# Six windowed-attention layers applied twice, with a middle block between

A Trainium2 kernel in raw Bass, and a series of changes to it. Each change is traced through the code, then its result is given.

The kernel keeps 2048 tokens of width 128 on chip and runs a stack of six layers twice, with another block in between. In each layer the attention works on 16 chunks of 128 tokens through a three-stage pipeline: step i projects chunk i (`do_a`), scores chunk i-1 (`do_b`) and finishes chunk i-2 (`do_c`), so a layer has steps 0 to 17. The feed-forward part `ffn` then works on four groups of 512 tokens. PE does the matmuls and transposes into the eight banks of `PS`, ACT copies them out and applies Exp and Gelu, DVE does softmax sums, norms and residual additions, pool multiplies rotations and probabilities, and SP issues the DMAs. Each engine runs its own stream, and counting semaphores order them; in step i `c(k)` stands for `first + i + k`, where `first` is the number of chunks in earlier layers.

## The inputs

The reference program's inputs, by name, type and shape:

~~~text
L0_attn_x: float32 [1, 2048, 128]
L0_attn_norm1_g: float32 [128]
L0_attn_norm1_b: float32 [128]
L0_attn_qkv_w: float32 [384, 128]
L0_attn_proj_w: float32 [128, 128]
L0_attn_proj_b: float32 [128]
L0_attn_norm2_g: float32 [128]
L0_attn_norm2_b: float32 [128]
L0_attn_fc1_w: float32 [512, 128]
L0_attn_fc1_b: float32 [512]
L0_attn_fc2_w: float32 [128, 512]
L0_attn_fc2_b: float32 [128]
L0_ffn_Wqkv: float32 [6, 128, 3072]
L0_ffn_q_scale: float32 [6, 64]
L0_ffn_k_scale: float32 [6, 64]
L0_ffn_Wo: float32 [6, 1024, 128]
L0_ffn_ln_g: float32 [6, 128]
L0_ffn_ln_b: float32 [6, 128]
L0_ffn_W1: float32 [6, 128, 682]
L0_ffn_b1: float32 [6, 682]
L0_ffn_W2: float32 [6, 341, 128]
L0_ffn_b2: float32 [6, 128]
~~~

## The kernel

This version passes the check below. Parts that the changes do not touch are left out, as marked.

~~~python
from contextlib import ExitStack
import numpy as np
import concourse.bass as bass
from concourse import mybir
F32 = mybir.dt.float32
BF16 = mybir.dt.bfloat16
I32 = mybir.dt.int32
ALU = mybir.AluOpType
ACT = mybir.ActivationFunctionType
AX = mybir.AxisListType
P = 128
NTOK = 2048
CH = 16
GT = 512
NG = NTOK // GT
DEPTH = 6
HEADS = 16
DH = 64
NP_ = HEADS // 2
WIN = 32
NW = P // WIN
DI = 341
FT = [(0, 114), (114, 114), (228, 113)]
MH = 8
EPS = 1e-5
QK_SCALE = 8.0
MASKED = -1.0e30
RSQRT_MAGIC = float(0x5F3759DF)
RAW, TQ, TK, SB, OB = 0, 2, 3, 4, 6
CEN, VAR, RB, HB, YB = 0, 1, 2, 3, 7
S_G, S_B, S_B2, S_B1A, S_B1G, NSMALL = 0, 1, 2, 3, 6, 9
M_G1, M_B1, M_PB, M_G2, M_B2, M_FC2B, M_FC1B, NMSMALL = 0, 1, 2, 3, 4, 5, 6, 10
def shape_constants():
# ... lines 34 to 41 left out
    rot = np.concatenate(
        [np.concatenate([cos, cos, -sin, sin], 1) * np.tile(s, 4) for s in (scale, 1.0 / scale)], 1)
    rot = rot.astype(np.float32).reshape(CH, P, 4 * DH).transpose(1, 0, 2)
    to_next = np.tile(base ** (P / (WIN // 2)), 4).astype(np.float32).reshape(P, 1)
    q, k = np.arange(P)[:, None] % WIN, np.arange(2 * WIN)[None, :]
# ... lines 47 to 51 left out
    return {
        "c_rot": np.ascontiguousarray(rot.reshape(P, CH * 4 * DH)),
        "c_next": to_next,
        "c_masks": np.ascontiguousarray(masks.reshape(P, 4 * WIN)),
# ... lines 56 to 59 left out
def build(nc, a, out):
    ctx = ExitStack()
    with ctx:
        def sb(name, shape, dt=F32):
            return ctx.enter_context(nc.sbuf_tensor(name, shape, dt))
        def sem(name):
            return ctx.enter_context(nc.semaphore(name))
        XR = sb("XR", [P, NTOK])
        XA = sb("XA", [P, NTOK + 1])
        XB = sb("XB", [P, NTOK + 1])
        ROT = sb("ROT", [P, CH, 4 * DH])
        NEXT = sb("NEXT", [P, 1])
        MASKF = sb("MASKF", [P, 2, 2 * WIN])
        MASK = sb("MASK", [P, 2, 2 * WIN], BF16)
        EYE = sb("EYE", [P, P])
        EYEB = sb("EYEB", [P, P], BF16)
        CENTER = sb("CENTER", [P, P])
        BLOCKS = sb("BLOCKS", [P, P])
        ONES = sb("ONES", [P, P])
        MEAN = sb("MEAN", [P, 1])
        WQKV = sb("WQKV", [P, 3 * HEADS * DH])
        WO = sb("WO", [P, NP_, P])
        QKS = sb("QKS", [P, 4 * DH])
        W1 = sb("W1", [P, 2 * DI])
        W2 = sb("W2", [P, 3, P])
        SMALL = sb("SMALL", [P, NSMALL])
        XS = sb("XS", [P, 2, P])
        RAWQK = sb("RAWQK", [P, 2, HEADS, DH])
        SQ = sb("SQ", [P, 2, HEADS, DH])
        SS = sb("SS", [P, 2 * HEADS])
        NX = sb("NX", [P, 2 * HEADS])
        NU = sb("NU", [P, 2 * HEADS])
        RN = sb("RN", [P, 2, HEADS])
        TAB = sb("TAB", [P, 4 * DH])
        QN = sb("QN", [P, 2, HEADS, DH])
        U = sb("U", [P, 2, HEADS, DH])
        V = sb("V", [P, 2, HEADS, DH])
        QT = sb("QT", [P, 2, NP_, P])
        KT = sb("KT", [P, 2, NP_, WIN + P])
        MX = sb("MX", [P, HEADS])
        SM = sb("SM", [P, 2, HEADS, 2 * WIN])
        SUM = sb("SUM", [P, 2, HEADS])
        PR = sb("PR", [P, HEADS, 2 * WIN])
        PT = sb("PT", [P, NP_, P])
        VS = sb("VS", [P, 2, HEADS * DH])
        V2 = sb("V2", [P, 2, NW, NP_ * DH])
        OT = sb("OT", [P, NP_, P])
        XF = sb("XF", [P, GT])
        D2 = QT[:, 0, 0:4, :].rearrange("p a b -> p (a b)")
        DG = QT[:, 0, 4:8, :].rearrange("p a b -> p (a b)")
        DIAG = QT[:, 1, 0:4, :].rearrange("p a b -> p (a b)")
# ... lines 111 to 114 left out
        XN = sb("XN", [P, 2, GT])
        gb_ = U[:, :, :, :].rearrange("p a b c -> p (a b c)")
        ht_ = V[:, :, :, :].rearrange("p a b c -> p (a b c)")
        GB = gb_.rearrange("p (i t) -> p i t", t=GT)
        HT = ht_.rearrange("p (i t) -> p i t", t=GT)
        XIO = QN[:, :, :, :].rearrange("p a b c -> p (a b c)").rearrange("p (c d) -> p c d", d=P)
        WQ_M = QKS[:, 0:P]
        WQM = sb("WQM", [P, P])
        WKVM = sb("WKVM", [P, 2 * P])
        PROJ = sb("PROJ", [P, P])
        FC1 = sb("FC1", [P, 4 * P])
        FC2 = sb("FC2", [P, 4, P])
        MSMALL = sb("MSMALL", [P, NMSMALL])
        QB = RAWQK[:, :, :, :].rearrange("p a b c -> p (a b c)")
        EL = SQ[:, 0, :, :].rearrange("p a b -> p (a b)")[:, 0:GT]
        K4 = SM[:, 0, :, :].rearrange("p a b -> p (a b)")[:, 0:GT].rearrange("p (j d) -> p j d", d=P)
        VX = sb("VX", [P, 4, P + 1])
        KVM = PR[:, 0:2, :].rearrange("p a b -> p (a b)")
        KSM = PR[:, 2:4, :].rearrange("p a b -> p (a b)")
        KS1 = sb("KS1", [P, 1])
        PS = ctx.enter_context(nc.psum_tensor("PS", [P, 8, 512], F32))
# ... lines 136 to 143 left out
        s_ready = sem("s_ready"); sm_ready = sem("sm_ready"); e_ready = sem("e_ready")
        rs_ready = sem("rs_ready"); p_ready = sem("p_ready")
        pt_ready = sem("pt_ready"); ptev = sem("ptev")
        v2_even = sem("v2_even"); v2_odd = sem("v2_odd")
        o_ready = sem("o_ready"); otev = sem("otev"); wo_ready = sem("wo_ready"); xb_ready = sem("xb_ready")
        xa_ready = sem("xa_ready")
        xf_ready = sem("xf_ready"); cen_ready = sem("cen_ready"); d2_ready = sem("d2_ready")
# ... lines 151 to 161 left out
        def lncount(inv):
            return 4 if inv == 0 else 4 + 4 * DEPTH + 12 + 4
        A_DMAS, F_DMAS, V2_DMAS = 3, 4, 16
        V2_INC = 16 * V2_DMAS
        def split(ap):
            return ap.rearrange("p (r j) d -> p r j d", r=2)
        def paired(ap):
            return ap.rearrange("p (j r) d -> p r j d", r=2)
        def per_dim(ap, n):
            return ap.unsqueeze(1).unsqueeze(1).broadcast_to([P, 2, NP_, n])
        def rep(ap, shape, axis):
            return ap.unsqueeze(axis).broadcast_to(shape)
        block = ctx.enter_context(nc.Block())
        def layers(eng, attn_step, attn_start, ffn, layer_end=None):
            def stack(inv):
                with eng.Fori(0, DEPTH) as lay:
                    first = eng.snap(lay * CH + inv * DEPTH * CH)
                    def counter(start):
                        kept = {}
                        def count(k):
                            if k not in kept:
                                kept[k] = eng.snap(start + k)
                            return kept[k]
                        return count
                    def v2count(pairs):
                        return eng.snap(lay * (CH // 2 * V2_INC) + (inv * DEPTH * CH // 2 + pairs) * V2_INC)
                    attn_start(inv, lay)
                    for i in (0, 1):
                        attn_step(i, i, counter(first + i), lambda k: v2count(k), True, i >= 1, False, i == 1)
                    with eng.Fori(0, CH // 2 - 1) as j:
                        at = eng.snap(first + j * 2)
                        c = counter(at + 2)
                        v2j = eng.snap(lay * (CH // 2 * V2_INC) + j * V2_INC + (inv * DEPTH * CH // 2) * V2_INC)
                        for p in (0, 1):
                            attn_step(p, eng.snap(j * 2 + (2 + p)), lambda k, p=p: c(k + p),
                                      lambda k: eng.snap(v2j + (k + 1) * V2_INC), True, True, True, False)
                    c = counter(first + CH)
                    v = lambda k: v2count(k + CH // 2)
                    attn_step(0, CH, c, v, False, True, True, False)
                    attn_step(1, CH + 1, lambda k: c(k + 1), v, False, False, True, False)
                    ffn(inv, lay)
            return stack
        @block.tensor
        def _(pe):
# ... lines 206 to 208 left out
            pe.wait_ge(x_in, 16)
            for c in range(CH):
                mm = pe.transpose(PS[:, c // 4, (c % 4) * P:(c % 4 + 1) * P], XIO[:, c, :], EYE[:, :])
                if c % 4 == 3:
                    mm.then_inc(xt_ready, 1)
            def ln_center(v, rhs, ready, value, prev=True):
                pe.wait_ge(ready, value)
                if prev:
                    pe.wait_ge(dg_ready, v)
                pe.matmul(PS[:, CEN, :], CENTER[:, :], rhs, start=True, stop=True).then_inc(cen_ready, 1)
            def ln_var(v, prev=True):
                pe.wait_ge(d2_ready, v + 1)
                if prev:
                    pe.wait_ge(r4_ready, v)
                for j in range(4):
                    mm = pe.matmul(PS[:, VAR, j:j + 1], D2[:, j * P:(j + 1) * P], MEAN[:, :], start=True, stop=True)
                mm.then_inc(var_ready, 1)
            def ln_spread(v, prev=True):
                pe.wait_ge(diag_ready, v + 1)
                if prev:
                    pe.wait_ge(ln_done, v)
                pe.matmul(PS[:, RB, :], ONES[:, :], DIAG, start=True, stop=True).then_inc(rb_ready, 1)
            def ln(v, rhs, ready, value):
                ln_center(v, rhs, ready, value)
                ln_var(v)
                ln_spread(v)
            def attn_start(inv, lay):
                pe.wait_ge(attn_w, pe.snap(lay * (16 * A_DMAS) + (inv * DEPTH + 1) * 16 * A_DMAS))
            def project(part, p, done):
                for b in range(2):
                    at = (2 * part + b) * 512
                    mm = pe.matmul(PS[:, RAW + b, :], XS[:, p, :], WQKV[:, at:at + 512], start=True, stop=True)
                mm.then_inc(done, 1)
            def turn(g, p, done):
                for qk in range(2):
                    for j in range(4):
                        pair = 4 * g + j
                        o = PS[:, TQ + qk, j * P:(j + 1) * P]
                        for src in (U, V):
                            mm = pe.matmul(o, src[:, qk, 2 * pair:2 * pair + 2, :].rearrange("p r d -> p (r d)"),
                                           EYE[:, :], is_transpose=True, start=(src is U), stop=(src is V),
                                           skip_group_check=True)
                mm.then_inc(done, 1)
            def step(p, i, c, v2, do_a, do_b, do_c, first):
                q = 1 - p
                if do_a:
                    pe.wait_ge(xs_ready, c(1))
                    if not isinstance(i, int) or i >= 1:
                        pe.wait_ge(v_evac, c(0))
                    project(0, p, raw_q)
                if do_b:
                    pe.wait_ge(u_ready, c(0))
                    pe.wait_ge(vv_ready, c(0))
                    if do_c:
                        pe.wait_ge(xb_ready, c(-2))
                    turn(0, q, t0_ready)
                if do_a:
                    pe.wait_ge(sq_q, c(1))
                    project(1, p, raw_k)
                if do_b:
                    pe.wait_ge(tev0, c(0))
                    turn(1, q, t1_ready)
                if do_a:
                    pe.wait_ge(sq_k, c(1))
                    project(2, p, raw_v)
                if do_b:
                    pe.wait_ge(tev1, c(0))
                    pe.wait_ge(halo_ready, c(0))
                    if do_c:
                        pe.wait_ge(sm_ready, c(-1))
                    for r in range(2):
                        pe.matmul(PS[:, SB + r, :], EYEB[:, :],
                                  rep(MASK[:, 1 if first else 0, :], [P, NP_, 2 * WIN], 1),
                                  start=True, stop=False, skip_group_check=True)
                    for j in range(NP_):
                        for w in range(NW):
                            for r in range(2):
                                mm = pe.matmul(PS[WIN * w:WIN * (w + 1), SB + r, j * 2 * WIN:(j + 1) * 2 * WIN],
                                               QT[DH * r:DH * (r + 1), q, j, WIN * w:WIN * (w + 1)],
                                               KT[DH * r:DH * (r + 1), q, j, WIN * w:WIN * (w + 2)],
                                               start=False, stop=True, skip_group_check=True)
                    mm.then_inc(s_ready, 1)
                if do_c:
                    pe.wait_ge(v2_odd if p else v2_even, v2(0))
                    pe.wait_ge(p_ready, c(-1))
                    if not do_b:
                        pe.wait_ge(xb_ready, c(-2))
                    for j in range(NP_):
                        mm = pe.matmul(PS[:, TQ + j // 4, (j % 4) * P:(j % 4 + 1) * P],
                                       PR[:, 2 * j:2 * j + 2, :].rearrange("p r k -> p (r k)"),
                                       EYE[:, :], is_transpose=True, start=True, stop=True,
                                       skip_group_check=True)
                    mm.then_inc(pt_ready, 1)
                    pe.wait_ge(init, 5)
                    pe.wait_ge(ptev, c(-1))
                    pe.wait_ge(otev, c(-2))
                    for j in range(NP_):
                        for w in range(NW):
                            for r in range(2):
                                half = DH * (j % 2)
                                at = (j // 2) * P + WIN * w
                                mm = pe.matmul(PS[half:half + DH, OB + r, at:at + WIN],
                                               V2[DH * r:DH * (r + 1), p, w, j * DH:(j + 1) * DH],
                                               PT[DH * r:DH * (r + 1), j, WIN * w:WIN * (w + 1)],
                                               start=True, stop=True, skip_group_check=True)
                    mm.then_inc(o_ready, 1)
                    pe.wait_ge(otev, c(-1))
                    for h in range(NP_):
                        mm = pe.matmul(PS[:, TQ, 0:P], WO[:, h, :], OT[:, h, :], start=(h == 0), stop=(h == NP_ - 1))
                    mm.then_inc(wo_ready, 1)
            def ffn(inv, lay):
                L = pe.snap(lay * 4 + (lncount(inv) + 0))
                G = pe.snap(lay * 4 + inv * DEPTH * 4)
                G3 = pe.snap(lay * 12 + inv * DEPTH * 12)
                pe.wait_ge(ffn_w, pe.snap(lay * (16 * F_DMAS) + (inv * DEPTH + 1) * 16 * F_DMAS))
                def xf(g):
                    return pe.snap(G + g + 1)
                ln_center(pe.snap(L + 0), XF[:, :], xf_ready, xf(0))
                ln_var(pe.snap(L + 0))
                ln_spread(pe.snap(L + 0))
                for g in range(NG):
                    more = g + 1 < NG
                    v = pe.snap(L + (g + 1))
                    if more:
                        ln_center(v, XF[:, :], xf_ready, xf(g + 1))
                    pe.wait_ge(ln_done, v)
                    for t in range(6):
                        gate, n = t < 3, t % 3
                        if t == 3 and more:
                            ln_var(v)
                        if g == 0 and t < 3:
                            pass
                        elif t in (1, 2):
                            pe.wait_ge(ht_ready, pe.snap(G3 + (3 * g - 3 + t)))
                        elif t == 0:
                            pe.wait_ge(gelu_ready, pe.snap(G3 + 3 * g))
                        elif t == 3:
                            pe.wait_ge(ht_ready, pe.snap(G3 + 3 * g))
                        else:
                            pe.wait_ge(gelu_ready, pe.snap(G3 + (3 * g + t - 3)))
                        at, rows = FT[n]
                        at += DI if gate else 0
                        pe.matmul(PS[0:rows, HB + (6 * g + t) % 4, :], W1[:, at:at + rows], XN[:, g % 2, :],
                                  start=True, stop=True).then_inc(h_ready, 1)
                    if more:
                        ln_spread(v)
                    pe.wait_ge(ht_ready, pe.snap(G3 + (3 * g + 3)))
                    if g > 0:
                        pe.wait_ge(xa_ready, pe.snap(G + (g + 4 + 4 * inv)))
                    for n, (_, rows) in enumerate(FT):
                        mm = pe.matmul(PS[:, YB, :], W2[0:rows, n, :], HT[0:rows, n, :], start=(n == 0), stop=(n == 2))
                    mm.then_inc(y_ready, 1)
            stack = layers(pe, step, attn_start, ffn)
            def norm_in(inv):
                for g in range(NG):
                    v = 0 if inv == 0 else lncount(1) - 4
                    ready, value = (xr_ready, NG) if inv == 0 else (xr_mid, NG)
                    r = XR[:, g * GT:(g + 1) * GT]
                    ln_center(v + g, r, ready, value, prev=v + g > 0)
                    ln_var(v + g, prev=v + g > 0)
                    ln_spread(v + g, prev=v + g > 0)
            norm_in(0)
            stack(0)
            pe.wait_ge(mid_w, 16 * 6)
            v0 = 4 + 4 * DEPTH
            for g in range(NG):
                ln(v0 + 2 * g, XR[:, g * GT:(g + 1) * GT], xr_half, NG)
# ... lines 376 to 389 left out
                for j in range(4):
                    mm = pe.matmul(PS[:, 7, 0:P + 1], K4[:, j, :], VX[:, j, :], start=(g == 0 and j == 0),
                                   stop=(g == NG - 1 and j == 3))
                mm.then_inc(kv_ready, 1)
            pe.wait_ge(kvm_ready, 1)
# ... lines 395 to 418 left out
            pe.wait_ge(xr_half, 2 * NG)
            for c in range(CH):
                mm = pe.transpose(PS[:, c // 4, (c % 4) * P:(c % 4 + 1) * P], XR[:, c * P:(c + 1) * P], EYE[:, :])
                if c % 4 == 3:
                    mm.then_inc(o_t, 1)
        @block.scalar
        def _(act):
            def ln(v, scale, prev=True):
                act.wait_ge(cen_ready, act.snap(v + 1) if not isinstance(v, int) else v + 1)
                act.activation(D2, PS[:, CEN, :], ACT.Square).then_inc(d2_ready, 1)
                if prev:
                    act.wait_ge(ln_done, v)
                act.activation(DG, PS[:, CEN, :], ACT.Copy, scale=scale).then_inc(dg_ready, 1)
# ... lines 432 to 437 left out
            def attn_start(inv, lay):
                act.wait_ge(init, 5)
                act.wait_ge(xa_ready, act.snap(lay * 4 + (inv * DEPTH * 4 + 4 + 4 * inv)))
            def step(p, i, c, v2, do_a, do_b, do_c, first):
                q = 1 - p
# ... lines 443 to 454 left out
                def evac(g, ready, done):
                    act.wait_ge(ready, c(0))
                    act.activation(QT[:, q, 4 * g:4 * g + 4, :], PS[:, TQ, :].rearrange("p (j t) -> p j t", t=P), ACT.Copy)
                    act.activation(KT[:, q, 4 * g:4 * g + 4, WIN:], PS[:, TK, :].rearrange("p (j t) -> p j t", t=P),
                                   ACT.Copy).then_inc(done, 1)
                if do_b:
                    evac(0, t0_ready, tev0)
                if do_a:
                    act.wait_ge(raw_k, c(1))
                    act.activation(RAWQK[:, 1].rearrange("p (b h) d -> p b (h d)", b=2), src, ACT.Copy)
                    act.activation(SQ[:, 1].rearrange("p (b h) d -> p b (h d)", b=2), src, ACT.Square).then_inc(sq_k, 1)
                if do_b:
                    evac(1, t1_ready, tev1)
                    act.wait_ge(tev1, c(0))
                    act.activation(KT[:, p, :, 0:WIN], KT[:, q, :, P:P + WIN], ACT.Copy,
                                   scale=NEXT[:, :]).then_inc(halo_ready, 1)
                if do_a:
                    act.wait_ge(raw_v, c(1))
                    if not isinstance(i, int):
                        act.wait_ge(v2_odd if p else v2_even, v2(0))
                        act.wait_ge(v2_even if p else v2_odd, v2(p))
                    elif i == 1:
                        act.wait_ge(v2_even, v2(1))
                    act.activation(VS[:, p, :].rearrange("p (b t) -> p b t", b=2), src, ACT.Copy).then_inc(v_evac, 1)
                if do_c:
                    act.wait_ge(pt_ready, c(-1))
                    act.activation(PT[:, :, :].rearrange("p (b j) t -> p b (j t)", b=2), PS[:, TQ:TQ + 2, :],
                                   ACT.Copy).then_inc(ptev, 1)
                if do_b:
                    act.wait_ge(sm_ready, c(0))
                    act.activation(SM[:, q], SM[:, q], ACT.Exp, scale=QK_SCALE).then_inc(e_ready, 1)
                if do_c:
                    act.wait_ge(o_ready, c(1))
                    act.activation(OT[:, :, :].rearrange("p (b j) t -> p b (j t)", b=2), PS[:, OB:OB + 2, :],
                                   ACT.Copy).then_inc(otev, 1)
            def ffn(inv, lay):
                L = act.snap(lay * 4 + lncount(inv))
                G3 = act.snap(lay * 12 + inv * DEPTH * 12)
                H6 = act.snap(lay * 24 + inv * DEPTH * 24)
                act.wait_ge(ffn_w, act.snap(lay * (16 * F_DMAS) + (inv * DEPTH + 1) * 16 * F_DMAS))
                def shifted(g):
                    if g > 0:
                        act.wait_ge(cen_ready, act.snap(L + g))
                    at = g * GT
                    act.activation(XF[0:DH, :], XB[0:DH, at + 1:at + 1 + GT], ACT.Copy)
                    act.activation(XF[DH:P, :], XB[DH:P, at:at + GT], ACT.Copy).then_inc(xf_ready, 1)
                act.wait_ge(xb_ready, act.snap(lay * CH + (inv * DEPTH + 1) * CH))
                shifted(0)
                ln(L, SMALL[:, S_G:S_G + 1])
                for g in range(NG):
                    if g + 1 < NG:
                        shifted(g + 1)
                        ln(act.snap(L + (g + 1)), SMALL[:, S_G:S_G + 1])
                    for n, (_, rows) in enumerate(FT):
                        act.wait_ge(h_ready, act.snap(H6 + (6 * g + n + 1)))
                        if g > 0:
                            act.wait_ge(ht_ready, act.snap(G3 + (3 * g - 2 + n)))
                        act.activation(GB[0:rows, n, :], PS[0:rows, HB + (6 * g + n) % 4, :], ACT.Gelu,
                                       bias=SMALL[0:rows, S_B1G + n:S_B1G + n + 1]).then_inc(gelu_ready, 1)
            stack = layers(act, step, attn_start, ffn)
            for g in range(NG):
                ln(g, 1.0, prev=g > 0)
            stack(0)
            act.wait_ge(mid_w, 16 * 6)
            v0 = 4 + 4 * DEPTH
            for g in range(NG):
                ln(v0 + 2 * g, 1.0)
# ... lines 522 to 537 left out
                    ins = act.activation(HT[:, n, :], PS[:, 3 + n, :], ACT.Gelu,
                                         bias=MSMALL[:, M_FC1B + n:M_FC1B + n + 1])
                ins.then_inc(mg_ready, 1)
            for g in range(NG):
                ln(lncount(1) - 4 + g, 1.0)
            stack(1)
            for b in range(4):
                act.wait_ge(o_t, b + 1)
                act.activation(XIO[:, 4 * b:4 * b + 4, :], PS[:, b, :].rearrange("p (c d) -> p c d", d=P),
                               ACT.Copy).then_inc(o_c, 1)
        @block.vector
        def _(dve):
            dve.memset(ONES[:, :], 1.0).then_inc(init, 1)
            dve.memset(MEAN[:, :], 1.0 / P).then_inc(init, 1)
            dve.memset(XA[:, 0:1], 0.0).then_inc(init, 1)
            dve.memset(XB[:, 0:1], 0.0).then_inc(init, 1)
            dve.memset(VX[:, :, P:P + 1], 1.0).then_inc(init, 1)
            dve.memset(VS[:, 1, :], 0.0).then_inc(o_ready, 2)
            dve.memset(KT[:, 0, :, 0:WIN], 0.0).then_inc(halo_ready, 1)
            def rsqrt(y, x, half, u, eps, eps_op):
                dve.tensor_scalar(x, x, eps, None, eps_op)
                dve.drain()
                dve.tensor_scalar(half, x, -0.5, None, ALU.mult)
                dve.tensor_scalar(u.bitcast(I32), x.bitcast(I32), 1, None, ALU.logical_shift_right)
                dve.drain()
                dve.tensor_scalar(y.bitcast(I32), u.bitcast(I32), -1.0, RSQRT_MAGIC, ALU.mult, ALU.add)
                for n in range(3):
                    dve.drain()
                    dve.tensor_tensor(u, y, half, ALU.mult)
                    dve.drain()
                    dve.tensor_tensor(u, u, y, ALU.mult)
                    dve.drain()
                    last = dve.scalar_tensor_tensor(y, u, 1.5, y, ALU.add, ALU.mult)
                return last
            def value(v, k):
                return v + k if isinstance(v, int) else dve.snap(v + k)
            def ln_rstd(v):
                dve.wait_ge(var_ready, value(v, 1))
                dve.tensor_copy(V4[:, :], PS[:, VAR, 0:4])
                dve.drain()
                rsqrt(R4[:, :], V4[:, :], NX4[:, :], NU4[:, :], EPS, ALU.add).then_inc(r4_ready, 1)
                dve.drain()
            def ln_diag(v, prev=True):
                if prev:
                    dve.wait_ge(rb_ready, v)
                for j in range(4):
                    ins = dve.tensor_scalar(DIAG[:, j * P:(j + 1) * P], EYE[:, :], R4[:, j:j + 1], None, ALU.mult)
                ins.then_inc(diag_ready, 1)
            def ln_apply(v, o, bias=None, done=None):
                dve.wait_ge(rb_ready, value(v, 1))
                dve.wait_ge(dg_ready, value(v, 1))
                ins = dve.tensor_tensor(o, DG, PS[:, RB, :], ALU.mult)
                if bias is not None:
                    dve.drain()
                    ins = dve.tensor_scalar(o, o, bias, None, ALU.add)
                ins.then_inc(ln_done, 1)
                if done is not None:
                    dve.engine_nop().then_inc(done, 1)
            def attn_start(inv, lay):
                pass
            def step(p, i, c, v2, do_a, do_b, do_c, first):
                q = 1 - p
                if do_a:
                    dve.wait_ge(sq_q, c(1))
                    dve.tensor_reduce(SS[:, 0:HEADS], SQ[:, 0], AX.X, ALU.add)
                    dve.wait_ge(sq_k, c(1))
                    dve.tensor_reduce(SS[:, HEADS:2 * HEADS], SQ[:, 1], AX.X, ALU.add)
                    dve.drain()
                    rsqrt(RN[:, :, :].rearrange("p a b -> p (a b)"), SS[:, :], NX[:, :], NU[:, :], 1e-24, ALU.max)
                    dve.drain()
                if do_b:
                    dve.wait_ge(s_ready, c(0))
                    sc = PS[:, SB:SB + 2, :].rearrange("p b (j k) -> p (b j) k", k=2 * WIN)
                    dve.tensor_reduce(MX[:, :], sc, AX.X, ALU.max)
                    dve.drain()
                    if not isinstance(i, int):
                        dve.wait_ge(p_ready, c(-2))
                    dve.tensor_tensor(SM[:, q], sc, rep(MX[:, :], [P, HEADS, 2 * WIN], 2),
                                      ALU.subtract).then_inc(sm_ready, 1)
                if do_a:
                    if not isinstance(i, int) or i >= 1:
                        dve.wait_ge(vv_ready, c(0))
                    for k in range(2):
                        ins = dve.tensor_tensor(QN[:, k], RAWQK[:, k], rep(RN[:, k, :], [P, HEADS, DH], 2), ALU.mult)
                    ins.then_inc(qn_ready, 1)
                    dve.drain()
                    dve.wait_ge(tab_ready, c(1))
                    if not isinstance(i, int) or i >= 1:
                        dve.wait_ge(t1_ready, c(0))
                    for k in range(2):
                        ins = dve.tensor_tensor(paired(U[:, k]), split(QN[:, k]),
                                                per_dim(TAB[:, 2 * k * DH:(2 * k + 1) * DH], DH), ALU.mult)
                    ins.then_inc(u_ready, 1)
                if do_b:
                    dve.wait_ge(e_ready, c(0))
                    dve.tensor_reduce(SUM[:, q, :], SM[:, q], AX.X, ALU.add)
                    dve.drain()
                    dve.reciprocal(SUM[:, q, :], SUM[:, q, :]).then_inc(rs_ready, 1)
                if do_c:
                    dve.wait_ge(wo_ready, c(-1))
                    at = (i - 2) * P + 1
                    dve.tensor_tensor(XB[:, bass.ds(at, P)], PS[:, TQ, 0:P], XA[:, bass.ds(at, P)],
                                      ALU.add).then_inc(xb_ready, 1)
            def ffn(inv, lay):
                L = dve.snap(lay * 4 + lncount(inv))
                G = dve.snap(lay * 4 + inv * DEPTH * 4)
                G3 = dve.snap(lay * 12 + inv * DEPTH * 12)
                H6 = dve.snap(lay * 24 + inv * DEPTH * 24)
                dve.wait_ge(ffn_w, dve.snap(lay * (16 * F_DMAS) + (inv * DEPTH + 1) * 16 * F_DMAS))
                ln_rstd(L)
                ln_diag(L)
                ln_apply(L, XN[:, 0, :], SMALL[:, S_B:S_B + 1])
                for g in range(NG):
                    v = dve.snap(L + (g + 1))
                    if g + 1 < NG:
                        ln_rstd(v)
                        ln_diag(v)
                    for n, (_, rows) in enumerate(FT):
                        dve.wait_ge(h_ready, dve.snap(H6 + (6 * g + n + 4)))
                        dve.wait_ge(gelu_ready, dve.snap(G3 + (3 * g + n + 1)))
                        if g > 0:
                            dve.wait_ge(y_ready, dve.snap(G + g))
                        dve.scalar_tensor_tensor(HT[0:rows, n, :], PS[0:rows, HB + (6 * g + n + 3) % 4, :],
                                                 SMALL[0:rows, S_B1A + n:S_B1A + n + 1], GB[0:rows, n, :],
                                                 ALU.add, ALU.mult).then_inc(ht_ready, 1)
                    if g + 1 < NG:
                        ln_apply(v, XN[:, (g + 1) % 2, :], SMALL[:, S_B:S_B + 1])
                    dve.wait_ge(y_ready, dve.snap(G + (g + 1)))
                    s = slice(1 + g * GT, 1 + (g + 1) * GT)
                    dve.scalar_tensor_tensor(XA[:, s], PS[:, YB, :], SMALL[:, S_B2:S_B2 + 1], XB[:, s],
                                             ALU.add, ALU.add).then_inc(xa_ready, 1)
            stack = layers(dve, step, attn_start, ffn)
            def norm_in(v, inv):
                for g in range(NG):
                    ln_rstd(v + g)
                    ln_diag(v + g, prev=v + g > 0)
                    ln_apply(v + g, XA[:, 1 + g * GT:1 + (g + 1) * GT], done=xa_ready)
            def add_half():
                for g in range(NG):
                    r = XR[:, g * GT:(g + 1) * GT]
                    dve.scalar_tensor_tensor(r, XA[:, 1 + g * GT:1 + (g + 1) * GT], 0.5, r,
                                             ALU.mult, ALU.add).then_inc(xr_half, 1)
# ... lines 680 to 684 left out
            dve.wait_ge(mid_w, 16 * 6)
            v0 = 4 + 4 * DEPTH
            for g in range(NG):
                s = slice(1 + g * GT, 1 + (g + 1) * GT)
# ... lines 689 to 735 left out
                dve.tensor_tensor(r, r, XB[:, s], ALU.add).then_inc(xr_mid, 1)
            norm_in(lncount(1) - 4, 1)
            stack(1)
            dve.drain()
            add_half()
        @block.gpsimd
        def _(pool):
            pool.wait_ge(consts, 16 * 6)
            def attn_start(inv, lay):
                pool.wait_ge(attn_w, pool.snap(lay * (16 * A_DMAS) + (inv * DEPTH + 1) * 16 * A_DMAS))
            def step(p, i, c, v2, do_a, do_b, do_c, first):
                if do_a:
                    if not isinstance(i, int) or i >= 1:
                        pool.wait_ge(u_ready, c(0))
                        pool.wait_ge(vv_ready, c(0))
                    rot = ROT[:, bass.ds(i, 1), :].rearrange("p a b -> p (a b)")
                    pool.tensor_tensor(TAB[:, :], rot, QKS[:, :], ALU.mult).then_inc(tab_ready, 1)
                if do_c:
                    pool.wait_ge(rs_ready, c(-1))
                    pool.wait_ge(pt_ready, c(-2))
                    pool.tensor_tensor(paired(PR[:, :, :]), split(SM[:, p]),
                                       split(SUM[:, p, :].unsqueeze(2)).broadcast_to([P, 2, NP_, 2 * WIN]),
                                       ALU.mult).then_inc(p_ready, 1)
                if do_a:
                    pool.wait_ge(tab_ready, c(1))
                    pool.wait_ge(qn_ready, c(1))
                    if not isinstance(i, int) or i >= 1:
                        pool.wait_ge(t1_ready, c(0))
                    half = DH // 2
                    for k in range(2):
                        for h in range(2):
                            t = TAB[:, (2 * k + 1) * DH + h * half:(2 * k + 1) * DH + (h + 1) * half]
                            ins = pool.tensor_tensor(paired(V[:, k])[:, :, :, h * half:(h + 1) * half],
                                                     split(QN[:, k])[:, :, :, (1 - h) * half:(2 - h) * half],
                                                     per_dim(t, half), ALU.mult)
                    ins.then_inc(vv_ready, 1)
            def ffn(inv, lay):
                pass
            stack = layers(pool, step, attn_start, ffn)
            stack(0)
            stack(1)
        @block.sync
        def _(sp):
            for t, n in ((EYE, "c_eye"), (CENTER, "c_center"), (BLOCKS, "c_blocks"), (NEXT, "c_next")):
                sp.dma_start(t[:, :], a[n]).then_inc(consts, 16)
            sp.dma_start(MASKF[:, :, :].rearrange("p a b -> p (a b)"), a["c_masks"]).then_inc(consts, 16)
            sp.dma_start(XIO, a["x"].rearrange("b (c p) d -> p (b c) d", p=P)).then_inc(x_in, 16)
            sp.dma_start(ROT[:, :, :].rearrange("p a b -> p (a b)"), a["c_rot"]).then_inc(consts, 16)
            def load_attn(lay):
                sp.dma_start(WQKV[:, :], a["wqkv"][bass.ds(lay, 1)].rearrange("l p n -> p (l n)")).then_inc(attn_w, 16)
                sp.dma_start(WO[:, :, :], a["wo"][bass.ds(lay, 1)].rearrange("l (h p) n -> p (l h) n", p=P)).then_inc(attn_w, 16)
                sp.dma_start(QKS[:, :], a["qks"][bass.ds(lay, 1), :].broadcast_to([P, 4 * DH])).then_inc(attn_w, 16)
            def load_ffn(lay):
                sp.dma_start(W1[:, :], a["w1"][bass.ds(lay, 1)].rearrange("l p n -> p (l n)")).then_inc(ffn_w, 16)
                sp.dma_start(W2[0:FT[0][1], 0:2, :],
                             a["w2"][bass.ds(lay, 1), 0:FT[2][0]].rearrange("l (i p) n -> p (l i) n", i=2)).then_inc(ffn_w, 16)
                sp.dma_start(W2[0:FT[2][1], 2, :],
                             a["w2"][bass.ds(lay, 1), FT[2][0]:DI].rearrange("l p n -> p (l n)")).then_inc(ffn_w, 16)
                sp.dma_start(SMALL[:, :], a["small"][bass.ds(lay, 1)].rearrange("l p n -> p (l n)")).then_inc(ffn_w, 16)
            load_attn(0)
            for t, n in ((WQM, "m_q"), (WKVM, "m_kv"), (PROJ, "m_proj"), (FC1, "m_fc1"), (MSMALL, "m_small")):
                sp.dma_start(t[:, :], a[n]).then_inc(mid_w, 16)
            sp.dma_start(FC2[:, :, :], a["m_fc2"].rearrange("(n p) d -> p n d", p=P)).then_inc(mid_w, 16)
            def attn_start(inv, lay):
                sp.wait_ge(init, 5)
                if inv == 0:
                    sp.wait_ge(xa_ready, sp.snap(lay * 4 + 4))
                else:
                    sp.wait_ge(xa_ready, sp.snap(lay * 4 + (DEPTH * 4 + 8)))
                load_ffn(lay)
            def step(p, i, c, v2, do_a, do_b, do_c, first):
                if not do_a:
                    return
                done = v2_odd if p else v2_even
                sp.wait_ge(v_evac, c(1))
                sp.wait_ge(o_ready, c(1))
                for r in range(2):
                    cols = slice(r * 512, (r + 1) * 512)
                    for w in range(NW):
                        own = VS[WIN * w:WIN * (w + 1), p, cols]
                        before = VS[WIN * (w - 1):WIN * w, p, cols] if w else VS[P - WIN:P, 1 - p, cols]
                        sp.dma_start(V2[DH * r:DH * r + WIN, p, w, :], before).then_inc(done, 16)
                        sp.dma_start(V2[DH * r + WIN:DH * (r + 1), p, w, :], own).then_inc(done, 16)
            def ffn(inv, lay):
                sp.wait_ge(init, 5)
                sp.wait_ge(xb_ready, sp.snap(lay * CH + (inv * DEPTH + 1) * CH))
                load_attn(lay + 1)
            sp.wait_ge(init, 5)
            sp.wait_ge(halo_ready, 1)
            stack = layers(sp, step, attn_start, ffn)
            stack(0)
            stack(1)
            sp.wait_ge(attn_w, 16 * A_DMAS * (2 * DEPTH + 1))
            for b in range(4):
                sp.wait_ge(o_c, b + 1)
                sp.dma_start(out.rearrange("b (c p) d -> p (b c) d", p=P)[:, 4 * b:4 * b + 4, :],
                             XIO[:, 4 * b:4 * b + 4, :]).then_inc(stored, 16)
            sp.wait_ge(stored, 16 * 4)
def kernel(**inputs):
    import concourse.bacc as bacc
    from concourse.bass_utils import run_bass_kernel_spmd
    def get(name):
        return np.ascontiguousarray(inputs[name])
    def again(w):
        return np.concatenate([w, w[:1]], 0)
    def swapped(w):
        return np.concatenate([w[:, DH // 2:], w[:, :DH // 2]], 1)
    def tiles(v):
        cols = np.zeros((v.shape[0], P, 3), v.dtype)
        for n, (at, rows) in enumerate(FT):
            cols[:, :rows, n] = v[:, at:at + rows]
        return cols
# ... lines 848 to 865 left out
    aps = {n: nc.dram_tensor(n, v.shape, mybir.dt.from_np(v.dtype), kind="ExternalInput").ap() for n, v in arrays.items()}
    out = nc.dram_tensor("out", (1, NTOK, P), F32, kind="ExternalOutput").ap()
# ... lines 868 to 871 left out
~~~

## The check

Each version is built for the chip and then run in the instruction-level simulator with its race detector on. The run must end, and the outputs must be finite and agree with the reference within bounds. A version can fail by a data race (a PSUM bank conflict among them), a semaphore race, a deadlock, NaN or inf, wrong values, a read of memory that it has not written, or a refusal by the build. The simulator fills memory that was never written with NaN and refuses most reads of bytes that still belong to an earlier tile.

## Change 1, to the kernel above

~~~diff
--- before.py
+++ after.py
@@ -260,7 +260,7 @@
                     pe.wait_ge(u_ready, c(0))
                     pe.wait_ge(vv_ready, c(0))
                     if do_c:
-                        pe.wait_ge(xb_ready, c(-2))
+                        pe.wait_ge(xb_ready, c(-1))
                     turn(0, q, t0_ready)
                 if do_a:
                     pe.wait_ge(sq_q, c(1))
@@ -290,9 +290,9 @@
                     mm.then_inc(s_ready, 1)
                 if do_c:
                     pe.wait_ge(v2_odd if p else v2_even, v2(0))
-                    pe.wait_ge(p_ready, c(-1))
+                    pe.wait_ge(p_ready, c(0))
                     if not do_b:
-                        pe.wait_ge(xb_ready, c(-2))
+                        pe.wait_ge(xb_ready, c(-1))
                     for j in range(NP_):
                         mm = pe.matmul(PS[:, TQ + j // 4, (j % 4) * P:(j % 4 + 1) * P],
                                        PR[:, 2 * j:2 * j + 2, :].rearrange("p r k -> p (r k)"),
@@ -301,7 +301,7 @@
                     mm.then_inc(pt_ready, 1)
                     pe.wait_ge(init, 5)
                     pe.wait_ge(ptev, c(-1))
-                    pe.wait_ge(otev, c(-2))
+                    pe.wait_ge(otev, c(-1))
                     for j in range(NP_):
                         for w in range(NW):
                             for r in range(2):
@@ -312,7 +312,7 @@
                                                PT[DH * r:DH * (r + 1), j, WIN * w:WIN * (w + 1)],
                                                start=True, stop=True, skip_group_check=True)
                     mm.then_inc(o_ready, 1)
-                    pe.wait_ge(otev, c(-1))
+                    pe.wait_ge(otev, c(0))
                     for h in range(NP_):
                         mm = pe.matmul(PS[:, TQ, 0:P], WO[:, h, :], OT[:, h, :], start=(h == 0), stop=(h == NP_ - 1))
                     mm.then_inc(wo_ready, 1)
@@ -336,7 +336,7 @@
                         gate, n = t < 3, t % 3
                         if t == 3 and more:
                             ln_var(v)
-                        if g == 0 and t < 3:
+                        if g == 0 and t < 4:
                             pass
                         elif t in (1, 2):
                             pe.wait_ge(ht_ready, pe.snap(G3 + (3 * g - 3 + t)))
@@ -477,7 +477,7 @@
                         act.wait_ge(v2_even, v2(1))
                     act.activation(VS[:, p, :].rearrange("p (b t) -> p b t", b=2), src, ACT.Copy).then_inc(v_evac, 1)
                 if do_c:
-                    act.wait_ge(pt_ready, c(-1))
+                    act.wait_ge(pt_ready, c(0))
                     act.activation(PT[:, :, :].rearrange("p (b j) t -> p b (j t)", b=2), PS[:, TQ:TQ + 2, :],
                                    ACT.Copy).then_inc(ptev, 1)
                 if do_b:
@@ -498,7 +498,7 @@
                     at = g * GT
                     act.activation(XF[0:DH, :], XB[0:DH, at + 1:at + 1 + GT], ACT.Copy)
                     act.activation(XF[DH:P, :], XB[DH:P, at:at + GT], ACT.Copy).then_inc(xf_ready, 1)
-                act.wait_ge(xb_ready, act.snap(lay * CH + (inv * DEPTH + 1) * CH))
+                act.wait_ge(xb_ready, act.snap(lay * CH + ((inv * DEPTH + 1) * CH + 1)))
                 shifted(0)
                 ln(L, SMALL[:, S_G:S_G + 1])
                 for g in range(NG):
@@ -554,6 +554,8 @@
             dve.memset(VX[:, :, P:P + 1], 1.0).then_inc(init, 1)
             dve.memset(VS[:, 1, :], 0.0).then_inc(o_ready, 2)
             dve.memset(KT[:, 0, :, 0:WIN], 0.0).then_inc(halo_ready, 1)
+            for started in (p_ready, pt_ready, otev, xb_ready):
+                dve.engine_nop().then_inc(started, 1)
             def rsqrt(y, x, half, u, eps, eps_op):
                 dve.tensor_scalar(x, x, eps, None, eps_op)
                 dve.drain()
@@ -752,7 +754,7 @@
                     pool.tensor_tensor(TAB[:, :], rot, QKS[:, :], ALU.mult).then_inc(tab_ready, 1)
                 if do_c:
                     pool.wait_ge(rs_ready, c(-1))
-                    pool.wait_ge(pt_ready, c(-2))
+                    pool.wait_ge(pt_ready, c(-1))
                     pool.tensor_tensor(paired(PR[:, :, :]), split(SM[:, p]),
                                        split(SUM[:, p, :].unsqueeze(2)).broadcast_to([P, 2, NP_, 2 * WIN]),
                                        ALU.mult).then_inc(p_ready, 1)
@@ -818,7 +820,7 @@
                         sp.dma_start(V2[DH * r + WIN:DH * (r + 1), p, w, :], own).then_inc(done, 16)
             def ffn(inv, lay):
                 sp.wait_ge(init, 5)
-                sp.wait_ge(xb_ready, sp.snap(lay * CH + (inv * DEPTH + 1) * CH))
+                sp.wait_ge(xb_ready, sp.snap(lay * CH + ((inv * DEPTH + 1) * CH + 1)))
                 load_attn(lay + 1)
             sp.wait_ge(init, 5)
             sp.wait_ge(halo_ready, 1)
~~~

DVE adds one starting increment to `p_ready`, `pt_ready`, `otev` and `xb_ready`, most waits on them rise by one, and the feed-forward tile at `g == 0`, `t == 3` loses its `ht_ready` wait. Two things are to be checked: whether pool has finished reading `SM[:, q]` before DVE overwrites it behind `p_ready` at `c(-2)`, and whether that tile's PSUM bank has been read out before PE writes it.

Pool reads `SM[:, q]` in step i-1, and its increment takes `p_ready` to 1 + first + i - 2, which is `c(-1)`. DVE's own wait at `c(-2)` is one short of that. Before it, however, DVE waits for `s_ready` at `c(0)`. PE raises that on step i's last score matmul, behind step i-1's `PR` transposes, and those follow `pe.wait_ge(p_ready, c(0))` at first + i - 1. The Trainium skill, "TensorE: Matmul & The Clock Gate", has matmuls complete in program order, so pool's read is over. At i == 2 the last reader is the earlier layer's step 17, behind the same PE wait.

Tile `t == 3` at `g == 0` writes bank `HB + 3`, bank 6. Step 17 left `OB` output there, and PE waited for `otev` at 1 + first + 16, ACT's copy of it, before the `WO` matmuls ahead of `ffn`. The dropped wait asked `ht_ready` for `G3`, which PE had already required at `g == 3` of the previous layer and which is 0 in the first. Each raised wait asks one more, which the starting increment supplies.

Verdict: it passes the check.

Result: the version passed the check.

## Change 2, on top of change 1

~~~diff
--- before.py
+++ after.py
@@ -613,7 +613,7 @@
                     dve.tensor_reduce(MX[:, :], sc, AX.X, ALU.max)
                     dve.drain()
                     if not isinstance(i, int):
-                        dve.wait_ge(p_ready, c(-2))
+                        dve.wait_ge(p_ready, c(-1))
                     dve.tensor_tensor(SM[:, q], sc, rep(MX[:, :], [P, HEADS, 2 * WIN], 2),
                                       ALU.subtract).then_inc(sm_ready, 1)
                 if do_a:
~~~

The DVE wait on `p_ready` before the subtraction into `SM[:, q]` rises from `c(-2)` to `c(-1)`. Two things are to be checked: whether pool can reach that `p_ready` count without anything DVE does after the wait, and whether the count, starting increment included, covers pool's last read of the `SM[:, q]` half being overwritten.

In step i the new wait asks for first + i - 1. One of these is the starting increment, so the last one needed is pool's multiply of step i-1. That multiply waits for `rs_ready` at first + i - 2, DVE's reciprocal of step i-2, and for `pt_ready` at first + i - 2, the starting increment plus PE's transposes through step i-2. Ahead of it in pool's stream, the `TAB` product needs `u_ready` and `vv_ready` at first + i - 1, and step i-2's `V` products need `qn_ready` at the same value; DVE and pool supply these in step i-2. Nothing behind DVE's step-i wait is needed.

DVE is about to overwrite `SM[:, q]`. With the parity flipped, step i-1's pool multiply read it as `split(SM[:, p])`, and its increment is the one that brings the count to 1 + (first + i - 2). At i == 2 the last reader is step 17 of the layer before, and first + 1 counts it; in the very first layer the value is 1, the starting increment, and no read precedes. The count therefore covers the last reader exactly.

Verdict: it passes the check.

Result: the version passed the check.

## Change 3, on top of change 2

~~~diff
--- before.py
+++ after.py
@@ -498,7 +498,7 @@
                     at = g * GT
                     act.activation(XF[0:DH, :], XB[0:DH, at + 1:at + 1 + GT], ACT.Copy)
                     act.activation(XF[DH:P, :], XB[DH:P, at:at + GT], ACT.Copy).then_inc(xf_ready, 1)
-                act.wait_ge(xb_ready, act.snap(lay * CH + ((inv * DEPTH + 1) * CH + 1)))
+                act.wait_ge(xb_ready, act.snap(lay * CH + (inv * DEPTH + 1) * CH))
                 shifted(0)
                 ln(L, SMALL[:, S_G:S_G + 1])
                 for g in range(NG):
~~~

The scalar engine's wait on `xb_ready` at the head of `ffn` drops by one, while the starting increment stays. Two things are to be checked: whether every `XB` column that `shifted(0)` reads is written by the time the lower count is reached, and whether the `shifted(g)` that reads the last chunk's columns is ordered after DVE's last `XB` addition through `cen_ready` and `ln_done`.

The wait now asks for first + 16. One of these is the starting increment, so 15 additions of this layer are complete, covering `XB` columns 1 to 1920. `shifted(0)` reads columns 1 to 512 in one half and 0 to 511 in the other, and column 0 comes from the opening memset. `shifted(1)` and `shifted(2)` reach no further than column 1536. All of these are written at the lower count.

`shifted(3)` reads columns 1536 to 2048, and chunk 15's addition writes 1921 to 2048. It is issued in pass `g == 2`, behind `cen_ready` at L + 3, which shows that PE has read the previous `XF`. Earlier, in pass `g == 0`, ACT's `ln` for L + 1 waited for `ln_done` at L + 1. DVE gives that on `ln_apply(L, ...)`, behind step 17's addition and the drains in `ln_rstd`; "PSUM — Partial Sum Buffer" in the Trainium skill calls VectorE's queue strict FIFO. The addition is thus finished. ACT's writes to `D2` and `DG`, inside `QT`, still follow `cen_ready` at L + 1, which PE raises behind its last score matmul.

Verdict: it passes the check.

Result: the version passed the check.

## Change 4, to the kernel above

~~~diff
--- before.py
+++ after.py
@@ -554,6 +554,8 @@
             dve.memset(VX[:, :, P:P + 1], 1.0).then_inc(init, 1)
             dve.memset(VS[:, 1, :], 0.0).then_inc(o_ready, 2)
             dve.memset(KT[:, 0, :, 0:WIN], 0.0).then_inc(halo_ready, 1)
+            for started in (p_ready, pt_ready, otev, xb_ready):
+                dve.engine_nop().then_inc(started, 1)
             def rsqrt(y, x, half, u, eps, eps_op):
                 dve.tensor_scalar(x, x, eps, None, eps_op)
                 dve.drain()
~~~

DVE adds one starting increment to each of `p_ready`, `pt_ready`, `otev` and `xb_ready`, and every wait on them keeps its value. Two things are to be checked: whether PE's `p_ready` wait at `c(-1)` still places its transposes of `PR` after pool's write of the same chunk, and whether PE's `otev` wait at `c(-1)` still places the `WO` matmuls after the copy into `OT`.

In step i pool's multiply into `PR` now brings `p_ready` to 1 + first + i - 1. PE's wait ahead of the `PR` transposes still asks for `c(-1)`, which is first + i - 1. In the first layer at i == 2 that value is 1, and the `engine_nop` alone supplies it; at that layer's later steps pool's multiply of step i-1 completes the count. The other pool count PE asks for in this step is `vv_ready` at `c(0)`, which reaches the `V` products of step i-1. Pool's `TAB` product and the `PR` multiply of step i come after those, so neither count includes the multiply that writes what PE is about to transpose.

ACT's copy into `OT` brings `otev` to 1 + first + i - 1, and PE's wait before the `WO` matmuls asks for first + i - 1. That wait falls one copy short in the same way, a second fault. In PE's stream the `WO` matmuls stand behind the transposes of the same step, so the unordered read of `PR` against pool's write is met first: a data race.

Verdict: it fails with a data race.

Result: the version failed with a data race.

~~~text
RaceCondition: Single-core race (core 0)
READ(PR) without proper synchronization with prior op WRITE(PR) which is Pool instruction #17, but this READ is only synchronized with Pool instructions through #15.
Prior Instruction I-5285 :  PL TensorTensor wait:S[pt_ready]>=R[Pool_tmp_5266] out=[dt.float32@PR_set:[[1024, 128], [64, 2], [128, 8], [1, 64]]] in=[dt.float32@SM_set:[[2048, 128], [1, 1024]], dt.float32@SUM_set:[[32, 128], [1, 16], [0, 64]]] op=AluOpType.mult  update:S[p_ready]++1
Current Instruction I-395 :  PE Matmult wait:S[p_ready]>=R[PE_tmp_316] out=[dt.float32@PS_set+1024:[[4096, 128], [1, 128]]] in=[dt.float32@EYE_set:[[128, 128], [1, 128]], dt.float32@PR_set:[[1024, 128], [1, 128]]] start_tensor_calc=True stop_tensor_calc=True is_transpose=True tile_size=(128, 128) tile_position=(0, 0) 
~~~

## Change 5, to the kernel above

~~~diff
--- before.py
+++ after.py
@@ -611,7 +611,7 @@
                     dve.tensor_reduce(MX[:, :], sc, AX.X, ALU.max)
                     dve.drain()
                     if not isinstance(i, int):
-                        dve.wait_ge(p_ready, c(-2))
+                        dve.wait_ge(p_ready, c(-1))
                     dve.tensor_tensor(SM[:, q], sc, rep(MX[:, :], [P, HEADS, 2 * WIN], 2),
                                       ALU.subtract).then_inc(sm_ready, 1)
                 if do_a:
~~~

The DVE wait on `p_ready` before the subtraction into `SM[:, q]` rises from `c(-2)` to `c(-1)`, with no starting increment on the semaphore. Two things are to be checked: whether pool's `rs_ready` and `pt_ready` waits ahead of that `p_ready` increment are met by earlier steps, and whether pool's `do_a` waits in the same step need nothing that DVE does after its own wait.

In step i the wait asks for first + i - 1, which is the count after pool's multiply of the same step, chunk i-2. That multiply waits for `rs_ready` at `c(-1)`, first + i - 1, which DVE's reciprocal of step i-1 supplies. It also waits for `pt_ready` at `c(-2)`, first + i - 2, supplied by PE's transposes of step i-1 (at i == 2, of step 17 of the layer before; in the very first layer the value is 0). Both belong to an earlier step than the wait. The wait runs only in the inner loop, where `do_c` is always True, so the increment exists for every one of them.

Ahead of the multiply in pool's step i stands the `TAB` product, whose `u_ready` and `vv_ready` waits at `c(0)` are met by step i-1's `U` and `V` products. The wait that needs DVE's later work, `pool.wait_ge(qn_ready, c(1))`, comes after the multiply and its increment of `p_ready`. Pool therefore raises the count without DVE moving, and no circle forms. The higher count also includes the last reader of `SM[:, q]`, step i-1's multiply or, at i == 2, that of step 17 in the layer before, so the overwrite stays ordered.

Verdict: it passes the check.

Result: the version passed the check.

## Change 6, to the kernel above

~~~diff
--- before.py
+++ after.py
@@ -498,7 +498,7 @@
                     at = g * GT
                     act.activation(XF[0:DH, :], XB[0:DH, at + 1:at + 1 + GT], ACT.Copy)
                     act.activation(XF[DH:P, :], XB[DH:P, at:at + GT], ACT.Copy).then_inc(xf_ready, 1)
-                act.wait_ge(xb_ready, act.snap(lay * CH + (inv * DEPTH + 1) * CH))
+                act.wait_ge(xb_ready, act.snap(lay * CH + ((inv * DEPTH + 1) * CH + 1)))
                 shifted(0)
                 ln(L, SMALL[:, S_G:S_G + 1])
                 for g in range(NG):
~~~

The scalar engine's wait on `xb_ready` at the head of `ffn` rises by one, with no other count altered. Two things are to be checked: whether `xb_ready` receives enough increments by the end of a layer's attention steps to reach the new value, and whether any further increment can come without the scalar engine passing this wait.

DVE adds one to `xb_ready` in each `do_c` step. A layer has such steps at i = 2 to 17, sixteen of them, so at the end of the first layer's attention the count is 16. ACT's wait there has `lay` and `inv` at 0 and asks for 16 + 1 = 17.

DVE's next addition to `xb_ready` lies in step i == 2 of the following layer, and DVE must pass its own `ffn` first. There `ln_rstd(L)` waits for `var_ready` at L + 1, with L = `lncount(0)` = 4, hence 5; PE's `norm_in(0)` gave four, one for each group. The fifth is in PE's `ln_var`, behind `ln_center(pe.snap(L + 0), XF[:, :], xf_ready, xf(0))`, which waits for `xf_ready` at 1. ACT raises that in `shifted(0)`, the call directly behind its wait for 17. ACT waits on DVE, DVE on PE and PE on ACT, with the counts held at 16 of 17, 4 of 5 and 0 of 1: a deadlock.

Verdict: it deadlocks.

Result: the version deadlocked.

~~~text
DeadlockException: Deadlock detected!
simulate(): machine quiescent with 12 timeline(s) still parked — deadlock:
  Core 0: ACT waits for DVE, DVE waits for PE, PE waits for ACT.
  The program has branches, so an instruction said to be still to come may never run.
  Core 0: ACT is stuck at I-2732 (Activation, kernel.py:499): xb_ready (Sem134) is 16 and must be >= 17. DVE I-3603 (TensorTensor, kernel.py:639) adds 1 on each pass of its loop, and DVE is stuck in that loop at I-3705; 7 more instructions would add to it.
  Core 0: DVE is stuck at I-3705 (TensorCopy, kernel.py:576): var_ready (Sem140) is 4 and must be >= 5. PE I-993 (Matmult, kernel.py:224) would add 1, but comes 7 instructions after I-983, where PE is stuck; 23 more instructions would add to it.
  Core 0: PE is stuck at I-983 (RegisterAlu,
~~~
